# A change to a kernel

A Trainium2 kernel in raw Bass. Each change is traced through the code before it is run; then its result is given, and at the end why.

## The kernel

This version passes the check below. Parts that the changes do not touch are left out, as marked.

~~~python
import struct
from contextlib import ExitStack
import concourse.bass as bass
from concourse import mybir
F32 = mybir.dt.float32
BF16 = mybir.dt.bfloat16
I32 = mybir.dt.int32
ALU = mybir.AluOpType
ACT = mybir.ActivationFunctionType
AX = mybir.AxisListType
def xattn_ffn_kernel(nc, x_dram, ctx_dram, lens_dram, wq_dram, wk_dram, wv_dram, wo_dram,
                     cent_dram, gamma_dram, beta_dram, w1_dram, b1_dram, w2_dram, b2_dram, out_dram):
    B, S, D = x_dram.shape
    P = 128
    H, DH = 16, D // 16
    CB = 4
    NCH = B // CB
    TOK = CB * S
    SG = 4
    SLOTS = CB * (H // SG)
    NPAIR = H // 2
# ... lines 22 to 28 stand in the diff
    ONE_ONE = struct.unpack("<f", struct.pack("<I", 0x3F803F80))[0]
    E, F, _ = w1_dram.shape
    FC = F // P
    T = B * S
    NTILE = -(-(T // P + E - 1) // 4) * 4
# ... lines 34 to 40 stand in the diff
    STEPS = NCH + 4
    assert S == P and D == P and DH == 8
    es = ExitStack()
    with es:
        def sb(name, shape, dt=F32):
            return es.enter_context(nc.sbuf_tensor(name, shape, dt))
# ... lines 47 to 50 left out
        q_scr = nc.dram_tensor("q_scr", (P, NT, TOK), BF16, kind="Internal").ap()
        k_scr = nc.dram_tensor("k_scr", (P, NT, TOK), BF16, kind="Internal").ap()
        m_scr = nc.dram_tensor("m_scr", (96, S), BF16, kind="Internal").ap()
        routed = nc.dram_tensor("routed", (E * T + P, PW), F32, kind="Internal").ap()
        x_all = sb("x_all", [P, B, D])
        ctx_in = sb("ctx_in", [P, CB, D])
        ctx_first = sb("ctx_first", [P, CB, D])
# ... lines 58 to 64 stand in the diff
        k_rest = sb("k_rest", [P, TOK])
        q_stack = [sb(f"q_stack{i}", [P, NPAIR, 2, TOK], BF16) for i in range(2)]
        k_stack = [sb(f"k_stack{i}", [P, NPAIR, TOK], BF16) for i in range(2)]
        v_blk = [sb(f"v_blk{i}", [P, CB, H, VW]) for i in range(2)]
        e_ring = sb("e_ring", [P, 4, SG, S])
        oT_raw = sb("oT_raw", [P, 2, 4 * S])
        o_norm = sb("o_norm", [P, H, DH])
# ... lines 72 to 79 stand in the diff
        w_raw = sb("w_raw", [P, 4, D])
        wT = sb("wT", [P, 4, D])
        stats = sb("stats", [P, CB, 6])
        x_mv = sb("x_mv", [P, CB, 2])
        x_neg_mean = sb("x_neg_mean", [P, B])
# ... lines 85 to 97 left out
        w1_stage = [sb(f"w1_stage{i}", [P, FC, D]) for i in range(2)]
# ... lines 99 to 102 left out
        w2T = sb("w2T", [P, E, FC * D])
        b1_row = sb("b1_row", [P, E, F])
        b2_row = sb("b2_row", [P, E, D])
        gammaT = sb("gammaT", [P, E])
        betaT = sb("betaT", [P, E])
        cent = sb("cent", [E, D])
# ... lines 109 to 118 left out
        feats = sb("feats", [P, CB, D])
        featsT = sb("featsT", [P, TOK])
# ... lines 121 to 128 left out
        before = sb("before", [P, E], BF16)
# ... lines 130 to 146 left out
        passed = sb("passed", [P, NTILE, E])
        tile_e = sb("tile_e", [P, NTILE, 1])
        tile_b = sb("tile_b", [P, NTILE, 1])
        tile_row = sb("tile_row", [P, NTILE], I32)
# ... lines 151 to 161 stand in the diff
        pj_bank = psum("pj_bank", [P, TOK])
        misc = psum("misc", [P, 512])
        mT_ps = misc[0:96, 384:384 + S // 2].bitcast(BF16)
        score_ps = misc[:, 448:448 + CB * E]
        rank_ps = misc[:, 480:480 + CB * E]
        names = ("weights_in ident_done x_in lens_in ctx_in_s wt_done wt_copied const_done mask_done "
                 "stats_done ln_step ln_pow rstd_ready ln_done xn_ready ctx_ready mchunk pj_done xT_ready ctxT_ready "
                 "q_hi k_hi q_rest_r k_rest_r q_mid k_mid q_lo k_lo keep_cols v_done v_ready scr_written "
                 "stack_in s_done max_done m_hi m_rest1 m_mid m_rest2 mp_ready mt_done mT_ready m_written m_in "
                 "st_done exp_done pv_done otraw_ready oq_done zinv_ready on_ready onT_done onT_ready "
                 "wo_done x1_done out_done0 out_done1 stacks_init v_init pool_turn sp_turn "
# ... lines 173 to 182 left out
        def _(sp):
            sp.dma_start(lens_i[:, :], lens_dram.rearrange("(o b) -> o b", o=1).broadcast_to([P, B])).then_inc(s["lens_in"], 16)
# ... lines 185 to 191 left out
            def load_expert(t, r):
                e = 2 * t + r
                if not (isinstance(t, int) and t == 0):
                    sp.wait_ge(s["w2t_done"], e - 1)
                    sp.wait_ge(s["w1t_done"], e - 1)
                    sp.sem_inc(s["sp_turn"])
                sp.dma_start(w1_stage[r][:, :, :], w1_dram[bass.ds(e, 1)].rearrange("o (c f) d -> f (o c) d", f=P)).then_inc(s[f"w_in{r}"], 16)
                sp.dma_start(w2_stage[r][:, :], w2_dram[bass.ds(e, 1)].rearrange("o d f -> d (o f)")).then_inc(s[f"w_in{r}"], 16)
            def load_ctx(c):
                src = ctx_dram[bass.ds(CB * c, CB)]
                sp.dma_start(ctx_in[:, :, :], src.rearrange("b t d -> t b d")).then_inc(s["ctx_in_s"], 16)
                sp.dma_start(ctx_first[:, :, :], src[:, 0:1, :].rearrange("b o d -> o b d").broadcast_to([P, CB, D])).then_inc(s["ctx_in_s"], 16)
# ... lines 204 to 210 left out
            sp.dma_start(b1_row[:, :, :], b1_dram.rearrange("(o e) f -> o e f", o=1).broadcast_to([P, E, F])).then_inc(s["vec_in"], 16)
            sp.dma_start(b2_row[:, :, :], b2_dram.rearrange("(o e) d -> o e d", o=1).broadcast_to([P, E, D])).then_inc(s["vec_in"], 16)
            def load_stack(r, half, columns):
                q_rows = q_scr.rearrange("(s i d) c t -> i (d c) s t", i=2, d=DH)
                for i in range(2):
                    sp.dma_start(q_stack[r][HROWS * i:HROWS * (i + 1), :, i, columns], q_rows[i][:, :, columns]).then_inc(s["stack_in"], 16)
                sp.dma_start(k_stack[r][0:SROWS, :, columns], k_scr.rearrange("(s i) c t -> (i c) s t", i=16)[:, :, columns]).then_inc(s["stack_in"], 16)
            def step(t, r):
                k = 2 * t + r
                known = isinstance(t, int)
                if not known or 1 <= k <= NCH:
                    if not known or k >= 3:
                        sp.wait_ge(s["st_done"], SLOTS * (k - 2))
                    sp.wait_ge(s["stack_in"], 96 * (k - 1) + 48)
                    sp.sem_inc(s["sp_turn"])
                    load_stack((r + 1) % 2, 1, slice(TOK // 2, TOK))
                if not known or k < NCH - 1:
                    sp.wait_ge(s["pj_done"], 4 * k + 3)
# ... lines 229 to 245 stand in the diff
                    sp.sem_inc(s["sp_turn"])
                    load_stack(r, 0, slice(0, TOK // 2))
            sp.wait_ge(s["stacks_init"], 4)
            step(0, 0)
# ... lines 250 to 264 left out
            def load_tile(t, q):
                i = 4 * t + q
                if not (isinstance(t, int) and t == 0):
                    sp.wait_ge(s["y_ready"], i - 3)
                    sp.sem_inc(s["sp_turn"])
                    sp.wait_ge(s[f"out_done{q % 2}"], 16 * (2 * t + q // 2 - 1))
                    sp.sem_inc(s["sp_turn"])
# ... lines 272 to 281 left out
        def _(pool):
            for m in (ident, ident16):
                pool.memset(m[:, :], 0.0).then_inc(s["ident_done"], 1)
            pool.wait_ge(s["ident_done"], 2)
            for m in (ident, ident16):
# ... lines 287 to 333 left out
            def residual(c, buf):
# ... lines 335 to 337 left out
                pool.tensor_tensor(rows[buf][:, :, D:2 * D], feats[:, :, :], x_all[:, bass.ds(CB * c, CB), :], ALU.add).then_inc(s["residual_ready"], 1)
            def scatter(c, buf):
# ... lines 340 to 342 left out
                pool.sem_inc(s["pool_turn"])
                for b in range(CB):
                    pool.indirect_dma_start(out=routed, out_offset=bass.IndirectOffsetOnAxis(ap=place[buf][:, b:b + 1], axis=0),
                                            in_=rows[buf][:, b, :], in_offset=None).then_inc(s["scattered"], 16)
            def low_part(k, parts, rest, ready, lo):
                pool.wait_ge(s[ready], k + 1)
                pool.tensor_tensor(parts[:, 2, :], rest[:, :], parts[:, 1, :], ALU.subtract).then_inc(s[lo], 1)
            def keep_columns(c, buf):
                if not (isinstance(c, int) and c < 2):
                    pool.wait_ge(s["pv_done"], PV_CREDIT + SLOTS * (c - 1))
                pool.sem_inc(s["pool_turn"])
                pool.tensor_copy(v_blk[buf][:, :, :, DH:2 * DH],
                                 keep[:, bass.ds(CB * c, CB)].unsqueeze(2).unsqueeze(3).broadcast_to([P, CB, H, DH])).then_inc(s["keep_cols"], 1)
            def step(t, r):
                k = 2 * t + r
                known = isinstance(t, int)
# ... lines 359 to 362 left out
                if not known or k < NCH:
                    low_part(k, k_parts, k_rest, "k_mid", "k_lo")
                if not known or 3 <= k < NCH + 3:
                    route_vars(k - 3)
                    residual(k - 3, (r + 1) % 2)
                if not known or 4 <= k < NCH + 4:
# ... lines 369 to 381 left out
            def store(t, q):
                pool.wait_ge(s["y_ready"], 4 * t + q + 1)
                pool.sem_inc(s["pool_turn"])
                pool.indirect_dma_start(out=out_rows, out_offset=bass.IndirectOffsetOnAxis(ap=tile_in[q][:, TOKEN:TOKEN + 1].bitcast(I32), axis=0),
                                        in_=y_out[q % 2][:, :], in_offset=None, bounds_check=T - 1, oob_is_err=False).then_inc(s[f"out_done{q % 2}"], 16)
# ... lines 387 to 390 left out
        def _(act):
            act.sem_inc(s["exp_done"], CREDIT)
            act.sem_inc(s["otraw_ready"], CREDIT)
            act.wait_ge(s["wt_done"], 1)
            act.activation(wT[:, :, :].rearrange("p a b -> p (a b)"), pj_bank[:, :], ACT.Copy).then_inc(s["wt_copied"], 1)
            act.wait_ge(s["centT_done"], 1)
            act.activation(centT[:, :], pj_bank[:, 0:E], ACT.Copy).then_inc(s["centT_ready"], 1)
            def expert_weights(t, r):
# ... lines 399 to 401 left out
                if late:
                    act.wait_ge(s["wb_done"], e - 1)
                    act.wait_ge(s["w1T_ready"], e - 1)
                act.activation(w1_rawT[r][:, :], st_bank[:, r].rearrange("p a b -> p (a b)"), ACT.Copy).then_inc(s["w1raw_ready"], 1)
# ... lines 406 to 412 stand in the diff
                    last = act.activation(xn[:, b, :], x_all[:, bass.ds(CB * c + b, 1), :].rearrange("p o d -> p (o d)"), ACT.Identity,
                                          bias=x_bias[:, bass.ds(CB * c + b, 1)], scale=rstd[:, bass.ds(CB * c + b, 1)])
                last.then_inc(s["xn_ready"], 1)
            def outputs_out(c, b):
                act.wait_ge(s["pv_done"], PV_CREDIT + SLOTS * c + 4 * b + 4)
                act.wait_ge(s["oq_done"], CB * c + b + 1)
                act.activation(oT_raw[:, b % 2, :], pv_bank[:, b % 2, :], ACT.Copy).then_inc(s["otraw_ready"], 1)
            def normed_out(c, b):
                act.wait_ge(s["onT_done"], 1 + CB * c + b + 1)
                act.activation(oT_norm[:, :], misc[:, 0:S], ACT.Copy).then_inc(s["onT_ready"], 1)
# ... lines 423 to 438 stand in the diff
                proj, vals, sc = (not known or a <= k < a + NCH for a in (0, 1, 1))
                st, tail, pick = (not known or a <= k < a + NCH for a in (2, 3, 4))
                more = not known or k < NCH - 1
                for pos in range(POS):
                    if st:
                        act.wait_ge(s["st_done"], SLOTS * (k - 2) + pos + 1)
                        act.wait_ge(s["pv_done"], SLOTS * (k - 2) + pos + 1)
                        act.activation(e_ring[:, pos % 4], st_bank[:, pos % 2], ACT.Exp).then_inc(s["exp_done"], 1)
                    if proj and pos == XT:
                        act.wait_ge(s["pj_done"], 4 * k + 1)
                        act.activation(xnT[:, :], pj_bank[:, :], ACT.Copy).then_inc(s["xT_ready"], 1)
                    if proj and pos == QQ:
                        act.wait_ge(s["pj_done"], 4 * k + 2)
                        if not (known and k == 0):
                            act.wait_ge(s["scr_written"], 96 * k)
                        act.activation(q_parts[:, 0, :], pj_bank[:, :], ACT.Copy, scale=QSCALE).then_inc(s["q_hi"], 1)
                    if proj and pos == QQ + 2:
                        act.wait_ge(s["q_rest_r"], k + 1)
                        act.activation(q_parts[:, 1, :], q_rest[:, :], ACT.Copy).then_inc(s["q_mid"], 1)
                    if vals and pos == VV:
                        act.wait_ge(s["v_done"], k)
                        if known and k == 1:
                            act.wait_ge(s["v_init"], 2)
                        if not known or k >= 3:
                            act.wait_ge(s["pv_done"], PV_CREDIT + SLOTS * (k - 2))
                        for b in range(CB):
                            act.activation(v_blk[(r + 1) % 2][:, b, :, 0:DH], pj_bank[:, S * b:S * (b + 1)].rearrange("p (h d) -> p h d", h=H),
# ... lines 466 to 472 stand in the diff
                    if proj and pos == KK + 2:
                        act.wait_ge(s["k_rest_r"], k + 1)
                        act.activation(k_parts[:, 1, :], k_rest[:, :], ACT.Copy).then_inc(s["k_mid"], 1)
                    if st and pos in (5, 9, 13):
                        outputs_out(k - 2, (pos - 5) // 4)
                    if tail and pos == 1:
                        outputs_out(k - 3, 3)
                    if st and pos in (8, 12):
                        normed_out(k - 2, (pos - 8) // 4)
                    if tail and pos in (0, 4):
# ... lines 483 to 493 stand in the diff
                        act.activation(gate_e[:, :, :], best[:, :, :], ACT.Exp, scale=-1.0).then_inc(s["gate_exp"], 1)
                    if tail and pos == 11:
                        act.wait_ge(s["pl_step"], NPL * (k - 2))
                        if not (known and k == 3):
                            act.wait_ge(s["scattered"], 16 + 16 * CB * (k - 4))
                        for b in range(CB):
                            last = act.activation(rows[(r + 1) % 2][:, b, 0:D], x_all[:, bass.ds(CB * (k - 3) + b, 1), :].rearrange("p o d -> p (o d)"),
                                                  ACT.Identity, bias=f_bias[:, b:b + 1], scale=f_rz[:, b:b + 1])
                        last.then_inc(s["z_ready"], 1)
                    if tail and pos == FT:
                        act.wait_ge(s["fT_done"], k - 2)
                        act.activation(featsT[:, :], pj_bank[:, :], ACT.Copy).then_inc(s["fT_ready"], 1)
                    if more and pos == 14:
                        act.wait_ge(s["pj_done"], 4 * k + 1)
# ... lines 508 to 535 left out
        def _(dve):
            dve.sem_inc(s["max_done"], CREDIT)
            dve.sem_inc(s["x1_done"], 1)
            for i in range(2):
                dve.memset(q_stack[i][:, :, :, :].rearrange("p a b t -> p (a b t)").bitcast(F32), 0.0).then_inc(s["stacks_init"], 1)
                dve.memset(k_stack[i][SROWS:MROWS, :, :].rearrange("p s t -> p (s t)").bitcast(F32), ONE_ONE).then_inc(s["stacks_init"], 1)
# ... lines 542 to 552 left out
            def chunk_stats(c):
# ... lines 554 to 559 left out
                dve.sem_inc(s["vec_turn"])
# ... lines 561 to 579 left out
            def mask_ctx(c):
                dve.tensor_copy(mask_chunk[:, :], masked_i[:, bass.ds(CB * c, CB)]).then_inc(s["mchunk"], 1)
                dve.wait_ge(s["mchunk"], 6 + c)
                dve.wait_ge(s["ctx_in_s"], 32 * (c + 1))
# ... lines 584 to 601 stand in the diff
                if late:
                    dve.wait_ge(s["wb_done"], e - 1)
                dve.tensor_copy(beta_cols[r][:, :], betaT[:, bass.ds(e, 1)].broadcast_to([P, P])).then_inc(s["beta_ready"], 1)
                dve.wait_ge(s["w1raw_ready"], e + 1)
# ... lines 606 to 610 left out
            def row_stats(c):
                dve.wait_ge(s["x1_done"], 1 + CB * (c + 1))
                for b in range(CB):
                    last = dve.bn_stats(f_stats[:, b, :], x_all[:, bass.ds(CB * c + b, 1), :])
                last.then_inc(s["stat_step"], 1)
                if not (isinstance(c, int) and c == 0):
                    dve.wait_ge(s["pl_step"], NPL * c)
                dve.wait_ge(s["stat_step"], c + 1)
                dve.sem_inc(s["vec_turn"])
                for b in range(CB):
                    last = dve.bn_aggr(f_mv[:, b, :], f_stats[:, b, :])
                last.then_inc(s["stats_ready"], 1)
                dve.wait_ge(s["stats_ready"], c + 1)
                dve.tensor_scalar(f_neg_mean[:, :], f_mv[:, :, 0], -1.0, None, ALU.mult)
                dve.tensor_scalar(f_vare[:, :], f_mv[:, :, 1], EPS, None, ALU.add).then_inc(s["route_vars"], 1)
            def normalise_rows(c):
                dve.wait_ge(s["pl_step"], NPL * c + 1)
                if not (isinstance(c, int) and c == 0):
                    dve.wait_ge(s["residual_ready"], c)
                    dve.wait_ge(s["fT_done"], c)
                for b in range(CB):
                    last = dve.tensor_scalar(feats[:, b, :], x_all[:, bass.ds(CB * c + b, 1), :].rearrange("p o d -> p (o d)"),
                                             f_mv[:, b, 0:1], f_rstd[:, b:b + 1], ALU.subtract, ALU.mult)
                last.then_inc(s["feats_ready"], 1)
            wide = [P, CB, E]
            every_expert = expert_id[:, :].unsqueeze(1).broadcast_to(wide)
            def choose(c, part):
                n = 3 * c
                if part == 0:
                    dve.wait_ge(s["score_done"], c + 1)
                    dve.tensor_copy(score[:, :, :], score_ps.rearrange("p (b e) -> p b e", e=E)).then_inc(s["score_read"], 1)
                    dve.wait_ge(s["score_read"], c + 1)
                    dve.tensor_reduce(best[:, :, 0], score[:, :, :], AX.X, ALU.max).then_inc(s["best_ready"], 1)
                if part == 1:
                    dve.wait_ge(s["best_ready"], c + 1)
                    dve.tensor_tensor(cand[:, :, :], score[:, :, :], best[:, :, :].broadcast_to(wide), ALU.is_lt).then_inc(s["choice_step"], 1)
                if part == 2:
                    dve.wait_ge(s["choice_step"], n + 1)
                    dve.scalar_tensor_tensor(out=cand[:, :, :], in0=cand[:, :, :], scalar=float(E), in1=every_expert,
                                             op0=ALU.mult, op1=ALU.add).then_inc(s["choice_step"], 1)
                if part == 3:
                    dve.wait_ge(s["choice_step"], n + 2)
                    dve.tensor_reduce(choice[:, :, 0], cand[:, :, :], AX.X, ALU.min).then_inc(s["choice_step"], 1)
                if part == 4:
                    dve.wait_ge(s["choice_step"], n + 3)
                    dve.tensor_tensor(onehot[:, :, :], choice[:, :, :].broadcast_to(wide), every_expert, ALU.is_equal).then_inc(s["onehot_ready"], 1)
            def placing(c, buf, part):
                if part == 0:
                    dve.wait_ge(s["onehot_ready"], c + 1)
                    with nc.allow_low_precision(reason="counts up to 32"):
                        dve.tensor_reduce(here[:, :], onehot[:, :, :].rearrange("p b e -> p e b"), AX.X, ALU.add).then_inc(s["here_ready"], 1)
                    dve.wait_ge(s["rank_done"], c + 1)
                    dve.tensor_tensor(place_f[:, :, :], rank_ps.rearrange("p (b e) -> p b e", e=E),
                                      expert_base[:, :].unsqueeze(1).broadcast_to(wide), ALU.add).then_inc(s["rank_read"], 1)
                    dve.wait_ge(s["gate_exp"], c + 1)
                    dve.tensor_scalar(gate_e[:, :, :], gate_e[:, :, :], 1.0, None, ALU.add).then_inc(s["place_step"], 1)
                if part == 1:
                    dve.wait_ge(s["rank_read"], c + 1)
                    dve.tensor_tensor(place_f[:, :, :], place_f[:, :, :], onehot[:, :, :], ALU.mult).then_inc(s["place_step"], 1)
                    dve.wait_ge(s["here_ready"], c + 1)
                    dve.tensor_tensor(before[:, :], before[:, :], here[:, :], ALU.add).then_inc(s["before_ready"], 1)
                if part == 2:
                    if not (isinstance(c, int) and c == 0):
                        dve.wait_ge(s["scattered"], 16 + 16 * CB * (c - 1))
                    dve.wait_ge(s["place_step"], 2 * c + 2)
                    dve.reciprocal(rows[buf][:, :, GATE:GATE + 1], gate_e[:, :, :])
                    dve.tensor_copy(rows[buf][:, :, TOKEN].bitcast(I32), token_f[:, :]).then_inc(s["row_ready"], 1)
                    with nc.allow_low_precision(reason="whole numbers below 2**24, one of them not zero"):
                        dve.tensor_reduce(place[buf][:, :], place_f[:, :, :], AX.X, ALU.add).then_inc(s["place_ready"], 1)
                    dve.wait_ge(s["row_ready"], c + 1)
                    dve.tensor_scalar(token_f[:, :], token_f[:, :], float(TOK), None, ALU.add).then_inc(s["token_next"], 1)
                    dve.wait_ge(s["token_next"], c + 1)
            def weigh(c, b):
                oq = misc[:, :].rearrange("q (h w) -> q h w", w=VW)
                n = CB * c + b
                dve.wait_ge(s["oq_done"], CREDIT + n + 1)
                dve.reciprocal(z_inv[:, :, :], oq[:, :, DH:DH + 1]).then_inc(s["zinv_ready"], 1)
                dve.wait_ge(s["zinv_ready"], n + 1)
                dve.wait_ge(s["onT_done"], 1 + n)
                dve.tensor_tensor(o_norm[:, :, :], oq[:, :, 0:DH], z_inv[:, :, :].broadcast_to([P, H, DH]), ALU.mult).then_inc(s["on_ready"], 1)
            def add_to_x(c, b):
                dve.wait_ge(s["wo_done"], CB * c + b + 1)
                xr = x_all[:, bass.ds(CB * c + b, 1), :].rearrange("p o d -> p (o d)")
                dve.tensor_tensor(xr, misc[:, S:2 * S], xr, ALU.add).then_inc(s["x1_done"], 1)
            def step(t, r):
                k = 2 * t + r
                known = isinstance(t, int)
                proj, sc = (not known or a <= k < a + NCH for a in (0, 1))
                st, tail, pick = (not known or a <= k < a + NCH for a in (2, 3, 4))
                more = not known or k < NCH - 1
                for pos in range(POS):
                    if tail and pos in (2, 6):
                        add_to_x(k - 3, 2 + pos // 4)
                    if st and pos in (10, 14):
                        add_to_x(k - 2, (pos - 10) // 4)
                    if pick and pos < 4:
                        choose(k - 4, pos + 1)
                    if pick and 7 <= pos <= 9:
                        placing(k - 4, r, pos - 7)
                    if sc:
                        dve.wait_ge(s["s_done"], SLOTS * (k - 1) + pos + 1)
                        if pos % 8 == 0 and not (known and k == 1 and pos == 0):
# ... lines 713 to 724 stand in the diff
                        row_stats(k - 3)
                    if tail and pos == 10:
                        normalise_rows(k - 3)
                    if proj and pos == QQ + 1:
                        dve.wait_ge(s["q_hi"], k + 1)
                        if not (known and k == 0):
                            dve.wait_ge(s["q_lo"], k)
                        dve.scalar_tensor_tensor(out=q_rest[:, :], in0=pj_bank[:, :], scalar=QSCALE, in1=q_parts[:, 0, :],
                                                 op0=ALU.mult, op1=ALU.subtract).then_inc(s["q_rest_r"], 1)
                    if proj and pos == KK + 1:
                        dve.wait_ge(s["k_hi"], k + 1)
                        if not (known and k == 0):
                            dve.wait_ge(s["k_lo"], k)
                        dve.tensor_tensor(k_rest[:, :], pj_bank[:, :], k_parts[:, 0, :], ALU.subtract).then_inc(s["k_rest_r"], 1)
                    if more and pos == 13:
                        dve.wait_ge(s["pj_done"], 4 * k + 3)
                        mask_ctx(k + 1)
            step(0, 0)
            x_stats(1, CB, B)
            dve.wait_ge(s["vec_in"], 80)
            expert_weights(0, 0)
# ... lines 746 to 763 left out
            link(dve.tensor_copy(count[:, :], pj_bank[:, 0:E]))
# ... lines 765 to 768 left out
            link(dve.tensor_tensor(has_tile[:, :, :], count[:, :].unsqueeze(2).broadcast_to([P, E, T // P]),
                                   tile_bound[:, :].unsqueeze(1).broadcast_to([P, E, T // P]), ALU.is_gt))
            link(dve.tensor_reduce(tiles[:, :], has_tile[:, :, :], AX.X, ALU.add))
            link(dve.tensor_tensor_scan(tiles_to[:, :], ones_e[:, :], tiles[:, :], 0.0, ALU.mult, ALU.add))
            wide = [P, NTILE, E]
            link(dve.tensor_tensor(passed[:, :, :], tile_id[:, :].unsqueeze(2).broadcast_to(wide), tiles_to[:, :].unsqueeze(1).broadcast_to(wide), ALU.is_ge))
            link(dve.tensor_reduce(tile_e[:, :, 0], passed[:, :, :], AX.X, ALU.add))
            link(dve.tensor_tensor(passed[:, :, :], passed[:, :, :], tiles[:, :].unsqueeze(1).broadcast_to(wide), ALU.mult))
            link(dve.tensor_reduce(tile_b[:, :, 0], passed[:, :, :], AX.X, ALU.add))
            link(dve.scalar_tensor_tensor(out=tile_b[:, :, 0], in0=tile_e[:, :, 0], scalar=float(T // P), in1=tile_b[:, :, 0], op0=ALU.mult, op1=ALU.subtract))
# ... lines 779 to 782 left out
            def turn_z(t, q):
# ... lines 784 to 787 left out
                dve.tensor_copy(zT[q % 2][:, :], (misc, pj_bank)[q % 2][:, 0:P]).then_inc(s["zT_ready"], 1)
# ... lines 789 to 796 left out
            def finish(t, q):
# ... lines 798 to 805 left out
                dve.scalar_tensor_tensor(out=y_out[q % 2][:, :], in0=y_sum[q % 2][:, :], scalar=tile_in[q][:, GATE:GATE + 1],
                                         in1=tile_in[q][:, D:2 * D], op0=ALU.mult, op1=ALU.add).then_inc(s["y_ready"], 1)
# ... lines 808 to 821 left out
        def _(pe):
            pe.sem_inc(s["pv_done"], PV_CREDIT)
            pe.sem_inc(s["oq_done"], CREDIT)
            pe.sem_inc(s["onT_done"], 1)
            pe.wait_ge(s["weights_in"], 64)
            pe.wait_ge(s["ident_done"], 4)
            for i in range(4):
                last = pe.transpose(pj_bank[:, D * i:D * (i + 1)], w_raw[:, i, :], ident[:, :])
# ... lines 830 to 832 left out
            pe.transpose(pj_bank[:, 0:E], cent[:, :], ident[0:E, 0:E]).then_inc(s["centT_done"], 1)
# ... lines 834 to 836 left out
            def expert_weights(t, r):
# ... lines 838 to 846 left out
                for c in range(FC):
                    last = pe.transpose(s_bank[:, r, c, :], w2_stage[r][:, P * c:P * (c + 1)], ident[:, :])
# ... lines 849 to 854 left out
            def queries_first(c, b):
# ... lines 856 to 858 left out
                for g in range(4):
                    last = pe.transpose(misc[:, S * g:S * (g + 1)], oT_raw[:, b % 2, S * g:S * (g + 1)], ident[:, :])
                last.then_inc(s["oq_done"], 1)
            def heads_first(c, b):
                pe.wait_ge(s["on_ready"], CB * c + b + 1)
                pe.transpose(misc[:, 0:S], o_norm[:, :, :].rearrange("q h d -> q (h d)"), ident[:, :]).then_inc(s["onT_done"], 1)
            def through_wo(c, b):
                pe.wait_ge(s["onT_ready"], CB * c + b + 1)
                pe.matmul(misc[:, S:2 * S], oT_norm[:, :], wT[:, 3, :], start=True, stop=True).then_inc(s["wo_done"], 1)
            def turn_max(c, half):
# ... lines 869 to 875 stand in the diff
                    pe.wait_ge(s["v_ready"], CB * (c + 1))
                    pe.wait_ge(s["keep_cols"], c + 1)
                if g == 0:
                    pe.wait_ge(s["otraw_ready"], CB * c + b + 1)
                pe.wait_ge(s["exp_done"], CREDIT + SLOTS * c + n + 1)
                for j in range(SG):
                    last = pe.matmul(pv_bank[32 * j:32 * (j + 1), b % 2, S * g:S * (g + 1)], v_blk[buf][:, b, SG * g + j, :],
                                     e_ring[:, n % 4, j, :], start=True, stop=True)
                last.then_inc(s["pv_done"], 1)
            def step(t, r):
                k = 2 * t + r
                known = isinstance(t, int)
                proj, vals, sc = (not known or a <= k < a + NCH for a in (0, 1, 1))
                st, tail, pick = (not known or a <= k < a + NCH for a in (2, 3, 4))
                for pos in range(POS):
# ... lines 891 to 897 stand in the diff
                                             q_stack[r][0:MROWS, 2 * g + j, :, S * b:S * (b + 1)], start=True, stop=True)
                        last.then_inc(s["st_done"], 1)
                    if sc:
                        if pos % 8 == 0:
                            pe.wait_ge(s["stack_in"], 96 * (k - 1) + 6 * pos + 48)
                        pe.wait_ge(s["max_done"], SLOTS * (k - 1) + pos + 1)
                        for j in range(4):
                            pr = 2 * g + j // 2
                            last = pe.matmul(s_bank[:, pos % 2, j, :], q_stack[(r + 1) % 2][0:SROWS, pr, j % 2, S * b:S * (b + 1)],
                                             k_stack[(r + 1) % 2][0:SROWS, pr, S * b:S * (b + 1)], start=True, stop=True)
                        last.then_inc(s["s_done"], 1)
                    if st and pos >= 2:
                        weighed(k - 2, (pos - 2) // 4, (pos - 2) % 4, r)
                    if tail and pos < 2:
                        weighed(k - 3, 3, 2 + pos, (r + 1) % 2)
                    if proj and pos == XT:
# ... lines 914 to 921 stand in the diff
                    if proj and pos == QQ:
                        pe.wait_ge(s["xT_ready"], k + 1)
# ... lines 924 to 952 stand in the diff
                        for b in range(CB):
                            last = pe.transpose(pj_bank[:, S * b:S * (b + 1)], feats[:, b, :], ident[:, :])
                        last.then_inc(s["fT_done"], 1)
                    if tail and pos == 3:
                        if st:
                            pe.wait_ge(s["mT_ready"], 2 * (k - 1))
                        queries_first(k - 3, 3)
                    if st and pos in (7, 11, 15):
                        if pos == 7 and pick:
                            pe.wait_ge(s["rank_read"], k - 3)
                        if pos == 11 and sc:
                            pe.wait_ge(s["mT_ready"], 2 * (k - 1) + 1)
                        if pos == 15 and tail:
                            pe.wait_ge(s["score_read"], k - 2)
                        queries_first(k - 2, (pos - 7) // 4)
                    if st and pos in (8, 12):
                        heads_first(k - 2, (pos - 8) // 4)
                    if tail and pos in (0, 4):
                        heads_first(k - 3, 2 + pos // 4)
                    if st and pos in (9, 13):
                        through_wo(k - 2, (pos - 9) // 4)
                    if tail and pos in (1, 5):
                        through_wo(k - 3, 2 + pos // 4)
                    if sc and pos == 10:
                        if st:
                            pe.wait_ge(s["x1_done"], 1 + CB * (k - 2) + 1)
                        turn_max(k - 1, 0)
                    if st and pos == 2:
                        if tail:
                            pe.wait_ge(s["x1_done"], 1 + CB * (k - 3) + 3)
                        turn_max(k - 2, 1)
                    if tail and pos == 14:
                        pe.wait_ge(s["fT_ready"], k - 2)
                        pe.wait_ge(s["x1_done"], 1 + (CB * (k - 2) + 2 if st else CB * (k - 2)))
                        for b in range(CB):
                            last = pe.matmul(score_ps[:, E * b:E * (b + 1)], featsT[:, S * b:S * (b + 1)], centT[:, :], start=True, stop=True)
                        last.then_inc(s["score_done"], 1)
                    if pick and pos == 6:
                        if tail:
                            pe.wait_ge(s["x1_done"], 1 + CB * (k - 2))
                        pe.wait_ge(s["onehot_ready"], k - 3)
                        pe.wait_ge(s["before_ready"], k - 4) if not (known and k == 4) else None
                        pe.matmul(rank_ps, upto[:, :], onehot[:, :, :].rearrange("p b e -> p (b e)"), start=True, stop=False)
                        pe.matmul(rank_ps, ones16[:, :], before[:, :].unsqueeze(1).broadcast_to([P, CB, E]), start=False, stop=False)
# ... lines 997 to 1018 left out
            pe.matmul(pj_bank[:, 0:E], ones16[:, :], before[:, :], start=True, stop=True).then_inc(s["count_done"], 1)
            def turn_z(t, q):
                pe.wait_ge(s[f"tile_in{q}"], 16 * (t + 1))
                pe.transpose((misc, pj_bank)[q % 2][:, 0:P], tile_in[q][:, 0:D], ident[:, :]).then_inc(s["zt_done"], 1)
# ... lines 1023 to 1080 left out
~~~

## The check

Each version is built for the chip and then run in the instruction-level simulator with its race detector on. The run must end, and the outputs must be finite and agree with the reference within bounds. A version can fail by a data race, a semaphore race, a deadlock, NaN or inf, wrong values, a read of memory that it has not written, or a refusal by the build. The simulator fills memory that was never written with NaN and refuses most reads of bytes that still belong to an earlier tile.

## Change 1, to the kernel above

~~~diff
--- before.py
+++ after.py
@@ -22,7 +22,7 @@
     NT = 6
     HROWS = NT * DH
     SROWS = 2 * HROWS
-    MROWS = SROWS + 6
+    MROWS = SROWS + 3
     VW = 32
     QSCALE = float(DH) ** -0.5
     EPS = 1e-5
@@ -34,7 +34,7 @@
     PW = 2 * D + 4
     GATE, TOKEN = 2 * D, 2 * D + 1
     NOWHERE = 1 << 20
-    XT, QQ, VV, CT, KK, FT = 0, 2, 4, 5, 7, 12
+    XT, QQ, CT, KK, VV, FT = 0, 2, 3, 5, 7, 12
     NXIN = 1 + NCH // 2
     NPL = 7
     POS = SLOTS
@@ -58,7 +58,7 @@
         mask_chunk = sb("mask_chunk", [P, CB], I32)
         xn = sb("xn", [P, CB, D])
         xnT = sb("xnT", [P, TOK])
-        ctxT = sb("ctxT", [P, TOK])
+        ctxT = [sb(f"ctxT{i}", [P, TOK]) for i in range(2)]
         q_parts = sb("q_parts", [P, 3, TOK], BF16)
         k_parts = sb("k_parts", [P, 3, TOK], BF16)
         q_rest = sb("q_rest", [P, TOK])
@@ -72,8 +72,8 @@
         oT_norm = sb("oT_norm", [P, S])
         z_inv = sb("z_inv", [P, H, 1])
         neg_max = sb("neg_max", [P, 2, H])
-        m_parts = sb("m_parts", [P, 2, 2, 3, NPAIR], BF16)
-        m_rest = sb("m_rest", [P, 2, 2, NPAIR])
+        m_parts = sb("m_parts", [P, 3, H, 2], BF16)
+        m_rest = sb("m_rest", [P, H, 2])
         mT = sb("mT", [96, S], BF16)
         ident = sb("ident", [P, P])
         ident16 = sb("ident16", [P, P], BF16)
@@ -151,11 +151,11 @@
         tile_expert = sb("tile_expert", [P, NTILE], I32)
         empty = sb("empty", [P, PW])
         tile_in = [e_ring[:, i].rearrange("p a b -> p (a b)")[:, 0:PW] for i in range(4)]
-        zT = [sb(f"zT{i}", [P, P]) for i in range(2)]
+        zT = [oT_raw[:, 0, P * i:P * (i + 1)] for i in range(4)]
         hid = w1_rawT
         hidT = w2_stage
-        y_sum = [sb(f"y_sum{i}", [P, D]) for i in range(2)]
-        y_out = [sb(f"y_out{i}", [P, D]) for i in range(2)]
+        y_sum = [oT_raw[:, 1, D * i:D * (i + 1)] for i in range(2)]
+        y_out = [xn[:, i] for i in range(4)]
         s_bank = psum("s_bank", [P, 2, SG, S])
         st_bank = psum("st_bank", [P, 2, SG, S])
         pv_bank = psum("pv_bank", [P, 2, 4 * S])
@@ -229,17 +229,17 @@
                     sp.sem_inc(s["sp_turn"])
                     load_ctx(k + 1)
                 if not known or k < NCH:
-                    sp.wait_ge(s["q_lo"], k + 1)
-                    sp.wait_ge(s["k_lo"], k + 1)
                     if not (known and k == 0):
                         sp.wait_ge(s["stack_in"], 96 * k)
-                    sp.sem_inc(s["sp_turn"])
-                    sp.dma_start(q_scr[:, 0:3, :], q_parts[:, 0:1, :].broadcast_to([P, 3, TOK])).then_inc(s["scr_written"], 16)
-                    sp.dma_start(k_scr[:, 0:3, :], k_parts[:, 0:3, :]).then_inc(s["scr_written"], 16)
-                    sp.dma_start(q_scr[:, 3:5, :], q_parts[:, 1:2, :].broadcast_to([P, 2, TOK])).then_inc(s["scr_written"], 16)
-                    sp.dma_start(k_scr[:, 3:5, :], k_parts[:, 0:2, :]).then_inc(s["scr_written"], 16)
-                    sp.dma_start(q_scr[:, 5:6, :], q_parts[:, 2:3, :]).then_inc(s["scr_written"], 16)
-                    sp.dma_start(k_scr[:, 5:6, :], k_parts[:, 0:1, :]).then_inc(s["scr_written"], 16)
+                    for scr, parts, ready, times in ((q_scr, q_parts, ("q_hi", "q_mid", "q_lo"), ((0, 1, 3), (1, 1, 2), (2, 1, 1))),
+                                                     (k_scr, k_parts, ("k_hi", "k_mid", "k_lo"), ((0, 1, 1), (0, 2, 1), (0, 3, 1)))):
+                        at = NT if parts is k_parts else 0
+                        for name, (part, n, copies) in zip(ready, times):
+                            sp.wait_ge(s[name], k + 1)
+                            at = at - n if parts is k_parts else at
+                            sp.dma_start(scr[:, at:at + n * copies, :], parts[:, part:part + n, :].broadcast_to([P, n * copies, TOK]) if copies > 1
+                                         else parts[:, part:part + n, :]).then_inc(s["scr_written"], 16)
+                            at = at + n * copies if parts is q_parts else at
                     sp.wait_ge(s["scr_written"], 96 * (k + 1))
                     if not known or k >= 2:
                         sp.wait_ge(s["st_done"], SLOTS * (k - 2) + SLOTS // 2)
@@ -406,7 +406,6 @@
                 act.wait_ge(s["w2t_done"], e + 1)
                 act.activation(w2T[:, bass.ds(e, 1), :].rearrange("p o n -> p (o n)"), s_bank[:, r].rearrange("p a b -> p (a b)"),
                                ACT.Copy).then_inc(s["w2T_ready"], 1)
-            m_rows_of = m_scr.rearrange("(b i p s) t -> i b p s t", b=2, i=2, p=3)
             def normalise(c):
                 act.wait_ge(s["ln_done"], (1 if isinstance(c, int) and c == 0 else 2))
                 for b in range(CB):
@@ -423,16 +422,14 @@
             def max_out(c, half):
                 act.wait_ge(s["mt_done"], 2 * c + half + 1)
                 if not (isinstance(c, int) and c == 0 and half == 0):
-                    act.wait_ge(s["m_in"], 64 * (2 * c + half))
+                    act.wait_ge(s["m_in"], 16 * (2 * c + half))
                 act.activation(mT[:, :], mT_ps, ACT.Copy).then_inc(s["mT_ready"], 1)
                 act.wait_ge(s["mT_ready"], 2 * c + half + 1)
                 act.dma_start(m_scr, mT[:, :]).then_inc(s["m_written"], 16)
             def max_rows(c, half, buf):
                 act.wait_ge(s["m_written"], 16 * (2 * c + half + 1))
-                for i in range(2):
-                    for b in range(2):
-                        act.dma_start(q_stack[buf][SROWS + 3 * i:SROWS + 3 * i + 3, :, i, S * (2 * half + b):S * (2 * half + b + 1)],
-                                      m_rows_of[i, b]).then_inc(s["m_in"], 16)
+                act.dma_start(q_stack[buf][SROWS:MROWS, :, :, 2 * S * half:2 * S * (half + 1)].rearrange("p s i t -> p (s i) t"),
+                              m_scr.rearrange("(p h b) t -> p h (b t)", p=3, b=2)).then_inc(s["m_in"], 16)
             def step(t, r):
                 k = 2 * t + r
                 known = isinstance(t, int)
@@ -466,7 +463,7 @@
                                            ACT.Copy, scale=keep[:, bass.ds(CB * (k - 1) + b, 1)]).then_inc(s["v_ready"], 1)
                     if proj and pos == CT:
                         act.wait_ge(s["pj_done"], 4 * k + 3)
-                        act.activation(ctxT[:, :], pj_bank[:, :], ACT.Copy).then_inc(s["ctxT_ready"], 1)
+                        act.activation(ctxT[r][:, :], pj_bank[:, :], ACT.Copy).then_inc(s["ctxT_ready"], 1)
                     if proj and pos == KK:
                         act.wait_ge(s["pj_done"], 4 * k + 4)
                         act.activation(k_parts[:, 0, :], pj_bank[:, :], ACT.Copy).then_inc(s["k_hi"], 1)
@@ -483,11 +480,11 @@
                         normed_out(k - 3, 2 + pos // 4)
                     if sc and pos == 10:
                         max_out(k - 1, 0)
-                    if sc and pos == 13:
+                    if sc and pos == 12:
                         max_rows(k - 1, 0, (r + 1) % 2)
                     if st and pos == 2:
                         max_out(k - 2, 1)
-                    if st and pos == 5:
+                    if st and pos == 4:
                         max_rows(k - 2, 1, r)
                     if pick and pos == 3:
                         act.wait_ge(s["best_ready"], k - 3)
@@ -584,18 +581,18 @@
                 dve.copy_predicated(ctx_in[:, :, :], mask_chunk[:, :].unsqueeze(2).broadcast_to([P, CB, D]), ctx_first[:, :, :]).then_inc(s["ctx_ready"], 1)
             mask_ctx(0)
             def max_parts(c, bp, known):
-                nm = neg_max[:, :, :].rearrange("q b (s i) -> q b i s", i=2)
+                nm = neg_max[:, :, :].rearrange("q b h -> q h b")
                 dve.wait_ge(s["max_done"], CREDIT + SLOTS * c + 8 * bp + 8)
                 if not (known and c == 0 and bp == 0):
                     dve.wait_ge(s["mt_done"], 2 * c + bp)
                 n = 2 * c + bp + 1
-                dve.tensor_copy(m_parts[:, :, :, 0, :], nm).then_inc(s["m_hi"], 1)
+                dve.tensor_copy(m_parts[:, 0], nm).then_inc(s["m_hi"], 1)
                 dve.wait_ge(s["m_hi"], n)
-                dve.tensor_tensor(m_rest[:, :, :, :], nm, m_parts[:, :, :, 0, :], ALU.subtract).then_inc(s["m_rest1"], 1)
+                dve.tensor_tensor(m_rest[:, :, :], nm, m_parts[:, 0], ALU.subtract).then_inc(s["m_rest1"], 1)
                 dve.wait_ge(s["m_rest1"], n)
-                dve.tensor_copy(m_parts[:, :, :, 1, :], m_rest[:, :, :, :]).then_inc(s["m_mid"], 1)
+                dve.tensor_copy(m_parts[:, 1], m_rest[:, :, :]).then_inc(s["m_mid"], 1)
                 dve.wait_ge(s["m_mid"], n)
-                dve.tensor_tensor(m_parts[:, :, :, 2, :], m_rest[:, :, :, :], m_parts[:, :, :, 1, :], ALU.subtract).then_inc(s["mp_ready"], 1)
+                dve.tensor_tensor(m_parts[:, 2], m_rest[:, :, :], m_parts[:, 1], ALU.subtract).then_inc(s["mp_ready"], 1)
             def expert_weights(t, r):
                 e = 2 * t + r
                 late = not (isinstance(t, int) and t == 0)
@@ -713,12 +710,12 @@
                             dve.wait_ge(s["mp_ready"], 2 * (k - 1) + pos // 8)
                         dve.tensor_reduce(neg_max[:, (pos // 4) % 2, SG * (pos % 4):SG * (pos % 4 + 1)], s_bank[:, pos % 2], AX.X, ALU.max,
                                           negate=True).then_inc(s["max_done"], 1)
-                        if pos % 8 == 7:
-                            max_parts(k - 1, pos // 8, known)
                     if tail and pos == 14:
                         choose(k - 3, 0)
                     if st and pos in (7, 11, 15):
                         weigh(k - 2, (pos - 7) // 4)
+                    if sc and pos % 8 == 7:
+                        max_parts(k - 1, pos // 8, known)
                     if tail and pos == 3:
                         weigh(k - 3, 3)
                     if tail and pos == 6:
@@ -869,7 +866,7 @@
                 pe.wait_ge(s["mp_ready"], 2 * c + half + 1)
                 if not (isinstance(c, int) and c == 0 and half == 0):
                     pe.wait_ge(s["mT_ready"], 2 * c + half)
-                pe.transpose(mT_ps, m_parts[:, :, :, :, :].rearrange("q b i p s -> q (b i p s)"), ident16[:, :]).then_inc(s["mt_done"], 1)
+                pe.transpose(mT_ps, m_parts[:, :, :, :].rearrange("q p h b -> q (p h b)"), ident16[:, :]).then_inc(s["mt_done"], 1)
             def weighed(c, b, g, buf):
                 n = SG * b + g
                 if n == 0:
@@ -891,7 +888,7 @@
                     b, g = pos // 4, pos % 4
                     if st:
                         if pos % 8 == 0:
-                            pe.wait_ge(s["m_in"], 64 * (2 * (k - 2) + pos // 8 + 1))
+                            pe.wait_ge(s["m_in"], 16 * (2 * (k - 2) + pos // 8 + 1))
                         pe.wait_ge(s["exp_done"], SLOTS * (k - 2) + pos + 1)
                         for j in range(2):
                             last = pe.matmul(st_bank[:, pos % 2, 2 * j:2 * j + 2, :], k_stack[r][0:MROWS, 2 * g + j, S * b:S * (b + 1)],
@@ -914,8 +911,10 @@
                         pe.wait_ge(s["xn_ready"], k + 1)
                         if not known or k >= 4:
                             pe.wait_ge(s["fT_ready"], k - 3)
+                        elif k == 1:
+                            pe.wait_ge(s["k_rest_r"], 1)
                         elif k:
-                            pe.wait_ge(s["k_rest_r"], k)
+                            pe.wait_ge(s["v_ready"], CB * (k - 1))
                         for b in range(CB):
                             last = pe.transpose(pj_bank[:, S * b:S * (b + 1)], xn[:, b, :], ident[:, :])
                         last.then_inc(s["pj_done"], 1)
@@ -924,29 +923,24 @@
                         pe.matmul(pj_bank[:, :], wT[:, 0, :], xnT[:, :], start=True, stop=True).then_inc(s["pj_done"], 1)
                     if vals and pos == VV:
                         if proj:
-                            pe.wait_ge(s["q_rest_r"], k + 1)
+                            pe.wait_ge(s["k_rest_r"], k + 1)
                         else:
                             pe.wait_ge(s["fT_ready"], k - 3)
                         for b in range(CB):
-                            last = pe.matmul(pj_bank[:, S * b:S * (b + 1)], ctxT[:, S * b:S * (b + 1)], wT[:, 2, :], start=True, stop=True)
+                            last = pe.matmul(pj_bank[:, S * b:S * (b + 1)], ctxT[(r + 1) % 2][:, S * b:S * (b + 1)], wT[:, 2, :], start=True, stop=True)
                         last.then_inc(s["v_done"], 1)
                     if proj and pos == CT:
                         pe.wait_ge(s["ctx_ready"], k + 1)
-                        if vals:
-                            pe.wait_ge(s["v_ready"], CB * k)
-                        else:
-                            pe.wait_ge(s["q_rest_r"], k + 1)
+                        pe.wait_ge(s["q_rest_r"], k + 1)
                         for b in range(CB):
                             last = pe.transpose(pj_bank[:, S * b:S * (b + 1)], ctx_in[:, b, :], ident[:, :])
                         last.then_inc(s["pj_done"], 1)
                     if proj and pos == KK:
                         pe.wait_ge(s["ctxT_ready"], k + 1)
-                        pe.matmul(pj_bank[:, :], wT[:, 1, :], ctxT[:, :], start=True, stop=True).then_inc(s["pj_done"], 1)
+                        pe.matmul(pj_bank[:, :], wT[:, 1, :], ctxT[r][:, :], start=True, stop=True).then_inc(s["pj_done"], 1)
                     if tail and pos == FT:
                         pe.wait_ge(s["feats_ready"], k - 2)
-                        if proj:
-                            pe.wait_ge(s["k_rest_r"], k + 1)
-                        elif vals:
+                        if vals:
                             pe.wait_ge(s["v_ready"], CB * k)
                         else:
                             pe.wait_ge(s["fT_ready"], k - 3)
~~~

### Trace

1. The diff, hunk by hunk.
 - `MROWS` goes from 102 to 99, so the stacks carry three max rows instead of six.
 - The positions become XT 0, QQ 2, CT 3, KK 5, VV 7, FT 12 (before: VV 4, CT 5, KK 7).
 - `ctxT` becomes two buffers.
 - `m_parts` is now [P,3,H,2] and `m_rest` is [P,H,2].
 - `zT` and `y_sum` alias `oT_raw`; `y_out` aliases `xn`.
 - SP writes `q_scr` and `k_scr` part by part, each after its own semaphore.
 - ACT loads the max rows with one DMA, so `m_in` counts 16 per half; `max_rows` moves to pos 12 and pos 4.
 - DVE `max_parts` has a new layout and moves behind `weigh`.
 - PE changes the `turn_max` layout, the `m_in` wait, and the `pj_bank` waits at XT, VV, CT and FT.

2. Max rows. The partition of `mT` is 32p + 2h + b. The source `"(p h b) t -> p h (b t)"` gives [3,16,256], and the destination `q_stack[96:99]` as `"p s i t -> p (s i) t"` is [3,16,256] at columns 256·half. The head is 2s+i on both sides, since scores use `pr = 2 * g + j // 2` and `j % 2`, and the reduce writes heads 4g+j. `k_stack` rows 96..98 are ones, so each (s,i) column receives hi+mid+low of its own head. In the old form i=0 and i=1 used separate rows; now the i column itself selects the value. The layout agrees.

3. `m_in` counts. One DMA per half gives 16. `max_out(c, half)` waits for 16·(2c+half): for c=0, half=1 that is 16, the first load. PE waits for 16·(2(k-2)+pos//8+1): at k=2, pos 0 it is 16, and at pos 8 it is 32. Is a row overwritten early? `max_rows(k-1,0)` at pos 12 of step k writes the buffer that chunk k-3 read in step k-1, and ACT waited for every `st_done` of that step. This one closes.

4. SP parts. For q, `at` runs 0, 3, 5 with sizes 3, 2, 1. For k, `at` starts at 6 and descends: part 0 alone at 5, parts 0:2 at 3..4, parts 0:3 at 0..2. The tiles match the old ones: k tiles 0,1,2 / 0,1 / 0. Parts 0:2 go after `k_mid`, parts 0:3 after `k_lo`. Six DMAs make 96, as `scr_written` expects.

5. `max_parts` behind `weigh`. At pos 7 DVE now first waits for `oq_done` of `queries_first(k-2, 0)`. PE reaches that at its own pos 7, needing `rank_read` (DVE `placing` at pos 7, ahead of the scores block) and `otraw_ready` (ACT pos 5). PE needs `mp_ready` only at pos 10. At pos 15 the same holds with `score_read` from DVE pos 14. No cycle there.

6. `pj_bank` reuse around the steps. XT at k=1 follows KK of step 0, guarded by `k_rest_r` 1. At k=2 it follows V of chunk 0, guarded by `v_ready` 4. At k=4 it follows FT of step 3, guarded by `fT_ready` 1. VV at pos 7 waits for `k_rest_r` k+1, after KK at pos 5 and DVE at pos 6. The data order is consistent. What remains is whether these waits can be met in each engine's program order.

7. CT at pos 3. PE now does, unconditionally under `proj and pos == CT`, `pe.wait_ge(s["q_rest_r"], k + 1)`. The increment comes from DVE under `proj and pos == QQ + 1`, which is also pos 3. What stands before it on DVE in pos 3? The listed order is the reduce, then `choose`, `weigh` for st, `max_parts`, then `if tail and pos == 3: weigh(k - 3, 3)`, later `row_stats`, `normalise_rows`, and only then the `q_rest` block. So `weigh(k-3, 3)` precedes `q_rest`.

8. What `weigh(k-3, 3)` needs, at k=3: n = 4·0+3 = 3, and `dve.wait_ge(s["oq_done"], CREDIT + n + 1)` asks for CREDIT+4. PE adds CREDIT once, and each `queries_first` adds 1. Step 2 calls it at pos 7, 11 and 15: the count is CREDIT+3. The fourth is `queries_first(k - 3, 3)` at pos 3 of step 3. Where is it in PE's order? The CT, KK and FT blocks come first in the body of the position, and `if tail and pos == 3:` stands after FT. So it is issued after the CT wait.

9. Running step 3, pos 3: PE does st, scores and `weighed`, then stops at `q_rest_r >= 4` (three steps have run, value 3). DVE finishes the reduce for pos 3, whose `s_done` PE gave before CT, then stops at `oq_done >= CREDIT+4`. PE's increment lies behind its wait, and DVE's lies behind its own. Can another engine raise either? The only printed increments of `q_rest_r` and `oq_done` are these, besides the initial credit. Each queue issues in order: the Trainium skill's architecture page gives each engine its own instruction stream and program counter, so neither passes its wait.

10. Why steps 0 to 2 get by: `tail` is false there, so DVE has no `weigh` before `q_rest`. The old code met `q_rest_r` first at VV, pos 4, after `queries_first` of pos 3; the old CT at pos 5 likewise. The cycle needs a step with both `proj` and `tail`, that is 3 ≤ k < NCH. The value of B is not printed, but the code's branches for k ≥ 4 with `proj` true and the symbolic loop, where both flags are true, point to more than three chunks.

11. Remaining places. The `ctxT` pair: step k writes r at pos 3 and VV at pos 7 of step k+1 reads it as (r+1)%2; the next write of r is in step k+2, behind that PE work. `zT`, `y_sum` and `y_out` reuse buffers whose attention readers are PE instructions preceding `zt_done`, on which the z path depends; some of those DVE lines are left out. FT waits for `v_ready` CB·k, matching VV.

12. Weighing: the layouts, counts and `pj_bank` data order hold. The circular wait between PE's CT and DVE's `weigh(k-3, 3)` depends on no schedule and is met at step 3, before any output. The forecast is that PE and DVE wait on each other for ever.

Verdict before the run: it deadlocks (chance of passing: 3 in 100).

### Result

The version deadlocked.

~~~text
DeadlockException: Deadlock detected!
simulate(): machine quiescent with 16 timeline(s) still parked — deadlock:
  Core 0: DVE waits for PE, PE waits for DVE.
  The program has branches, so an instruction said to be still to come may never run.
  Core 0: DVE is stuck at I-2329 (Reciprocal, kernel.py:684): oq_done (Sem148) is 5 and must be >= 6. PE I-4451 (Matmult, kernel.py:857) would add 1, but comes 8 instructions after I-4441, where PE is stuck; 20 more instructions would add to it.
  Core 0: PE is stuck at I-4441 (Matmult, kernel.py:936): q_rest_r (Sem122) is 3 and must be >= 4. DVE I-2335 (TensorScalarPtr, kernel.py:729) would add 1, but comes 4 instructions after I-2329, where DVE is stuck; 4 more instructions would add to it.
  C
~~~

## Trying a fix

Steps 7 to 9 found this. With CREDIT 2, DVE's `oq_done` 5 against 6 is `weigh(0, 3)`; PE's `q_rest_r` 3 against 4 is CT at step 3. DVE must give `q_rest` before that `weigh`, keeping CT at its new position. The message is cut.

~~~diff
--- before.py
+++ after.py
@@ -717,6 +717,4 @@
                     if sc and pos % 8 == 7:
                         max_parts(k - 1, pos // 8, known)
-                    if tail and pos == 3:
-                        weigh(k - 3, 3)
                     if tail and pos == 6:
                         row_stats(k - 3)
@@ -729,4 +727,6 @@
                         dve.scalar_tensor_tensor(out=q_rest[:, :], in0=pj_bank[:, :], scalar=QSCALE, in1=q_parts[:, 0, :],
                                                  op0=ALU.mult, op1=ALU.subtract).then_inc(s["q_rest_r"], 1)
+                    if tail and pos == 3:
+                        weigh(k - 3, 3)
                     if proj and pos == KK + 1:
                         dve.wait_ge(s["k_hi"], k + 1)
~~~

At pos 3, `q_rest` needs only `q_hi` from ACT's pos 2 and the previous `q_lo`, so PE passes CT and issues `queries_first(k - 3, 3)`, which frees `weigh`. `heads_first` at pos 4 still follows it. All counts and buffer sizes stay. The remaining risk is a race or wait that the deadlock hid, in the aliased `oT_raw` and `xn` buffers or the left-out lines; the printed pos 5 to 15 orders show no second cycle. Chance of passing: 82 in 100.

The patched version passed the check.

The run confirms that serving `q_rest_r` before `weigh(k - 3, 3)` breaks the circle; it does not prove the left-out lines one by one, and the patched version was not run on a chip. The patch cures the fault. It gives up starting that `weigh` before `q_hi` and `q_lo` have arrived. PE is another place to mend: issue `queries_first(k - 3, 3)` ahead of its `CT` block. That version was not run.

## Why change 1 failed

Each engine meets its waits in program order. The Trainium skill's architecture page gives each engine its own stream, synchronized only by semaphores, so a chip would hang too (not run). Before the change, the first `q_rest_r` wait in a step with `proj` and `tail` was `VV` at 4, after `queries_first` at 3, so DVE's `weigh` was already served.

The trace in hindsight. The forecast of a deadlock was right, and steps 7 to 9 decided it.

In step 5, "PE needs `mp_ready` only at pos 10" holds for the half that DVE gives at pos 7. It is false for the half given at pos 15, which `turn_max(k - 2, 1)` needs at pos 2 of the next step. Step 10 is false if it means the same wait by "the old CT at pos 5 likewise". With `vals`, the old CT waited for `v_ready` at CB·k; it used `q_rest_r` only otherwise.

Step 10 inferred more than three chunks without B; the result confirms a step 3 with `proj`. Step 11 rested partly on left-out lines. The patched version touches no layout or count and passed, so in the simulator the doubts of steps 2 to 6 and 11 are settled for this check.

To carry over. When a wait is added or comes earlier in an engine's program, list what stands before the matching increment on the other engine, and check whether any of it needs, directly or through a third engine, something that the waiting engine issues later. Do so for each combination of flags that a step can meet.
